# A change to a kernel

A Trainium2 kernel in raw Bass. Each change is traced through the code before it is run; then its result is given, and at the end why.

## The inputs

The reference program's inputs, by name, type and shape:

~~~text
L0_attn_x: float32 [8, 512, 128]
L0_attn_W_write: float32 [128, 128]
L0_attn_W_gate: float32 [1, 128]
L0_attn_W_out: float32 [128, 128]
L0_attn_W_beta: float32 [1, 128]
L0_attn_W_alpha: float32 [1, 128]
L0_attn_dt_bias: float32 [1]
L0_attn_A_log: float32 [1]
L0_ffn_Wqkv: float32 [6, 128, 3072]
L0_ffn_q_scale: float32 [6, 64]
L0_ffn_k_scale: float32 [6, 64]
L0_ffn_Wo: float32 [6, 1024, 128]
L0_ffn_ln_g: float32 [6, 128]
L0_ffn_ln_b: float32 [6, 128]
L0_ffn_W1: float32 [6, 128, 682]
L0_ffn_b1: float32 [6, 682]
L0_ffn_W2: float32 [6, 341, 128]
L0_ffn_b2: float32 [6, 128]
L1_attn_wq: float32 [128, 1, 128]
L1_attn_wk: float32 [128, 1, 128]
L1_attn_wv: float32 [128, 1, 128]
L1_attn_wo: float32 [1, 128, 128]
L1_ffn_Wg: float32 [128, 8]
L1_ffn_bg: float32 [8]
L1_ffn_W1: float32 [8, 128, 512]
L1_ffn_b1: float32 [8, 512]
L1_ffn_W2: float32 [8, 512, 128]
L1_ffn_b2: float32 [8, 128]
L2_attn_Wqk: float32 [128, 128]
L2_attn_bqk: float32 [128]
L2_attn_Wv: float32 [128, 128]
L2_attn_bv: float32 [128]
L2_attn_gamma: float32 [2, 128]
L2_attn_beta: float32 [2, 128]
L2_attn_rel_emb: float32 [32, 1]
L2_ffn_router_w: float32 [128, 8]
L2_ffn_router_b: float32 [8]
L2_ffn_W1: float32 [8, 128, 512]
L2_ffn_b1: float32 [8, 512]
L2_ffn_W2: float32 [8, 512, 128]
L2_ffn_b2: float32 [8, 128]
L3_attn_Wq: float32 [128, 128]
L3_attn_bq: float32 [128]
L3_attn_Wk: float32 [128, 128]
L3_attn_bk: float32 [128]
L3_attn_Wv: float32 [128, 128]
L3_attn_bv: float32 [128]
L3_attn_Wo: float32 [128, 128]
L3_attn_bo: float32 [128]
L3_ffn_Wg: float32 [8, 128]
L3_ffn_W1: float32 [8, 128, 512]
L3_ffn_b1: float32 [8, 512]
L3_ffn_W2: float32 [8, 512, 128]
L3_ffn_b2: float32 [8, 128]
~~~

## The kernel

This version passes the check below. Parts that the changes do not touch are left out, as marked.

~~~python
import math
import numpy as np
import concourse.bass as bass
from concourse import mybir
from contextlib import ExitStack
F32 = mybir.dt.float32
F32R = mybir.dt.float32r
BF16 = mybir.dt.bfloat16
I32 = mybir.dt.int32
ALU = mybir.AluOpType
ACT = mybir.ActivationFunctionType
AX = mybir.AxisListType.X
P = 128
SEQS = 8
TOKENS = 512
# ... lines 16 to 36 left out
class Normaliser:
    def __init__(self, nc, ph, g, banks, x_hat=None):
        self.nc, self.g, self.turned = nc, g, banks
# ... lines 40 to 44 left out
        self.wait_taken, self.stats_ready, self.aggregated, self.var_ready, self.rstd_ready, self.x_hat_ready, self.turned_ready, self.xh_ready = (
            ph.sem(f"ln_{n}") for n in ("wait_taken", "stats_ready", "aggregated", "var_ready", "rstd_ready", "x_hat_ready", "turned_ready", "xh_ready"))
# ... lines 47 to 51 left out
    def vector(self, dve):
        nc, g, at = self.nc, self.g, self.at
        with dve.Fori(1, SEQS // 2 + 1) as pair:
            def tile(i, t):
                return g.X[:, bass.ds(pair * 2 + (i - 2), 1), t * P:(t + 1) * P]
            for i in range(2):
                for t in range(TILES):
                    last = nc.vector.bn_stats(self.stats[:, i, t, :].unsqueeze(1), tile(i, t))
                last.then_inc(self.stats_ready, 1)
            for i in range(2):
                dve.wait_ge(self.stats_ready, at(pair, i))
# ... lines 63 to 65 left out
                last.then_inc(self.aggregated, 1)
                dve.wait_ge(self.aggregated, at(pair, i))
                nc.vector.tensor_scalar(self.var_eps[:, i], self.mean_var[:, i, :, 1], LN_EPS, None, ALU.add).then_inc(self.var_ready, 1)
# ... lines 69 to 77 left out
    def gpsimd(self, pool):
        nc, g, at = self.nc, self.g, self.at
        with pool.Fori(1, SEQS // 2 + 1) as pair:
            for i in range(2):
                pool.wait_ge(self.var_ready, at(pair, i))
# ... lines 83 to 95 left out
    def scalar(self, act):
        nc, g, at = self.nc, self.g, self.at
        act.sem_inc(self.xh_ready, 2)
        with act.Fori(1, SEQS // 2 + 1) as pair:
            for i in range(2):
                act.wait_ge(self.turned_ready, at(pair, i) + 2)
                act.sem_inc(self.wait_taken, 1)
                nc.scalar.copy(g.XH[:, bass.ds(pair * 2 + (i - 2), 1), :], self.turned[i][:].unsqueeze(1)).then_inc(self.xh_ready, 1)
        self.finished(act)
def moe_phase(nc, g, name, w, gelu, top2):
    E, FC = 8, 4
# ... lines 107 to 110 left out
    CHUNKS, AHEAD, BUFS = 4, 6, 8
    LOGITS, LISTS = 6, 7
    RANKS, TOTALS = 2, 3
    def body(ph):
        w1 = ph.sb("w1", [P, E, FC, P])
        wt_hi, wt_lo = (ph.sb(n, [P, 2, FC, P], F32R) for n in ("wt_hi", "wt_lo"))
        w2 = ph.sb("w2", [P, E, FC, P])
# ... lines 118 to 157 left out
        made = ph.sb("made", [P, BUFS, P])
        xt_hi, xt_lo = (ph.sb(n, [P, 2, P], F32R) for n in ("xt_hi", "xt_lo"))
        hid = ph.sb("hid", [P, 2, FC, P])
        back = [v[:].rearrange("p e b f -> p (e b) f") for v in (w1, w2)]
        bank = ph.ps("bank", [P, 8, 512])
        names = ["small_loaded", "w1_loaded", "w2_loaded", "b1_loaded", "router_turned", "router_ready", "stats_ready", "aggregated", "var_ready",
                 "rstd_ready", "shift_ready", "rows_ready", "rows_stored", "turned", "xh_ready", "wt_hi_ready", "wt_lo_ready",
# ... lines 165 to 183 left out
        def of(s):
            return slice(s * TILES, (s + 1) * TILES)
# ... lines 186 to 190 left out
        with nc.Block() as block:
            @block.sync
            def _(sp):
# ... lines 194 to 208 left out
                sp.dma_start(w2[:], w["w2"].rearrange("e (b f) d -> f e b d", f=P)).then_inc(q["w2_loaded"], 16)
# ... lines 210 to 212 left out
            def _(act):
                for s in range(SEQS):
                    act.wait_ge(q["shift_ready"], s + 1)
# ... lines 216 to 223 left out
                for c in range(CHUNKS):
                    part = slice(c * SPAN, (c + 1) * SPAN)
# ... lines 226 to 265 left out
            def _(pe):
# ... lines 267 to 277 left out
                def logits(s):
# ... lines 279 to 281 left out
                    for t in range(s * TILES, (s + 1) * TILES):
                        last = nc.tensor.matmul(bank[:, LOGITS, t * E:(t + 1) * E], g.XH[:, s, (t % TILES) * P:(t % TILES + 1) * P], wg[:], start=True, stop=True)
# ... lines 284 to 318 left out
                def down(j):
# ... lines 320 to 323 left out
                    for b in range(FC):
                        last = nc.tensor.matmul(bank[:, 6 + j % 2, 0:P], hid[:, j % 2, b, :], w2[:, bass.ds(e, 1), b, :], start=(b == 0), stop=(b == FC - 1))
# ... lines 326 to 335 left out
            def _(pool):
                for s in range(SEQS):
                    pool.wait_ge(q["var_ready"], s + 1)
                    nc.gpsimd.tensor_tensor(rstd[:, of(s)], var_eps[:, of(s)], g.minus_half[:, 0:TILES], ALU.pow).then_inc(q["rstd_ready"], 1)
                pool.wait_ge(q["small_loaded"], SMALL_LOADS)
                for c in range(CHUNKS):
                    part = slice(c * SPAN, (c + 1) * SPAN)
# ... lines 343 to 351 left out
                def send(j):
                    pool.wait_ge(q["y_ready"], j + 1)
                    nc.gpsimd.indirect_dma_start(g.y_rows, bass.IndirectOffsetOnAxis(ap=put[:, j:j + 1], axis=0),
                                                 made[:, j % BUFS, :], None).then_inc(sent[j % BUFS], 16)
# ... lines 356 to 363 left out
            def _(dve):
                def row_stats(s):
                    for t in range(s * TILES, (s + 1) * TILES):
                        last = nc.vector.bn_stats(stats[:, t, :], token(t))
                    last.then_inc(q["stats_ready"], 1)
                def row_variance(s):
                    dve.wait_ge(q["stats_ready"], s + 1)
                    for t in range(s * TILES, (s + 1) * TILES):
                        last = nc.vector.bn_aggr(mean_var[:, t, :], stats[:, t, :])
                    last.then_inc(q["aggregated"], 1)
                    dve.wait_ge(q["aggregated"], s + 1)
                    nc.vector.tensor_scalar(var_eps[:, of(s)], mean_var[:, of(s), 1], LN_EPS, None, ALU.add).then_inc(q["var_ready"], 1)
                def row_shift(s):
                    dve.wait_ge(q["rstd_ready"], s + 1)
                    nc.vector.scalar_tensor_tensor(shift[:, of(s)], mean_var[:, of(s), 0], -1.0, rstd[:, of(s)], ALU.mult, ALU.mult).then_inc(q["shift_ready"], 1)
                def copy_rows(s):
                    dve.wait_ge(q["turned"], s + 1)
                    nc.vector.tensor_copy(g.XH[:, s, :], bank[:, s % 2, :]).then_inc(q["xh_ready"], 1)
# ... lines 382 to 459 left out
                for c in range(CHUNKS):
                    part = slice(c * SPAN, (c + 1) * SPAN)
# ... lines 462 to 493 left out
                def finish(j, e):
# ... lines 495 to 497 left out
                    nc.vector.tensor_tensor(made[:, j % BUFS, :], bank[:, 6 + j % 2, 0:P], b2[:, bass.ds(e, 1), :].rearrange("p a d -> p (a d)"), ALU.add).then_inc(q["y_ready"], 1)
# ... lines 499 to 519 left out
def softmax_attention_phase(nc, g, name, w, causal_only):
    rope = causal_only
    Q_BANK, ROT_BANK, K_BANK, SCORE, TURNED, OUT = 0, 1, 2, (3, 4), 5, (6, 7)
    def body(ph):
# ... lines 524 to 555 left out
        bank = ph.ps("bank", [P, 8, TOKENS])
        names = ["loaded", "rot_ready", "stats_ready", "aggregated", "var_ready", "rstd_ready", "shift_ready", "x_hat_ready", "x_turned", "xs_ready",
# ... lines 558 to 565 left out
        def after(eng, key, count):
            if count > 0:
                eng.wait_ge(q[key], count)
        def nth(s, t):
            return s * TILES + t + 1
        def is_seq(s):
            return 0 <= s < SEQS
        with nc.Block() as block:
            @block.sync
            def _(sp):
                for dst, key in ((wq, "wq"), (wk, "wk"), (wv, "wv"), (wo, "wo"), (mask, "mask")):
                    sp.dma_start(dst[:], w[key]).then_inc(q["loaded"], 16)
# ... lines 578 to 580 left out
                else:
                    for i, key in enumerate(("bq", "bk", "bv")):
                        sp.dma_start(bias[:, i:i + 1], w[key].unsqueeze(1)).then_inc(q["loaded"], 16)
                    sp.dma_start(bo[:], w["bo"].partition_broadcast(P)).then_inc(q["loaded"], 16)
            @block.scalar
            def _(act):
# ... lines 587 to 601 left out
                def key(s):
# ... lines 603 to 616 left out
                def normalise(s):
                    act.wait_ge(q["shift_ready"], s + 1)
# ... lines 619 to 626 left out
                for s in range(-2, SEQS):
# ... lines 628 to 637 left out
                    if is_seq(s + 1) and not rope:
                        key(s + 1)
# ... lines 640 to 746 left out
            def _(pool):
# ... lines 748 to 751 left out
                for s in range(-2, SEQS):
                    if is_seq(s + 2):
                        pool.wait_ge(q["var_ready"], s + 3)
# ... lines 755 to 760 left out
            def _(dve):
# ... lines 762 to 782 left out
                def row_stats(s):
                    after(dve, "aggregated", s)
                    for t in range(TILES):
                        last = nc.vector.bn_stats(stats[:, t, :], g.X[:, s, t * P:(t + 1) * P])
                    last.then_inc(q["stats_ready"], 1)
                    dve.wait_ge(q["stats_ready"], s + 1)
                    for t in range(TILES):
                        last = nc.vector.bn_aggr(mean_var[:, t, :], stats[:, t, :])
                    last.then_inc(q["aggregated"], 1)
                    dve.wait_ge(q["aggregated"], s + 1)
                    after(dve, "rstd_ready", s)
                    nc.vector.tensor_scalar(var_eps[:], mean_var[:, :, 1], LN_EPS, None, ALU.add).then_inc(q["var_ready"], 1)
                def row_shift(s):
                    dve.wait_ge(q["rstd_ready"], s + 1)
                    after(dve, "x_hat_ready", s)
                    nc.vector.scalar_tensor_tensor(shift[:], mean_var[:, :, 0], -1.0, rstd[:], ALU.mult, ALU.mult).then_inc(q["shift_ready"], 1)
# ... lines 799 to 837 left out
def chunk_attention_phase(nc, g, name, w):
    PAIRS = SEQS // 2
    SPAN = 2 * P - 1
    def body(ph):
# ... lines 842 to 877 left out
        with nc.Block() as block:
# ... lines 879 to 892 left out
            def _(act):
# ... lines 894 to 897 left out
                with act.Fori(1, PAIRS + 1) as pair:
                    def at(i):
                        return (pair - 1) * 2 + (i + 1)
                    for i in range(2):
                        nc.scalar.copy(xs[:, i], g.XH[:, bass.ds(pair * 2 + (i - 2), 1), :].rearrange("p a t -> p (a t)")).then_inc(q["xs_ready"], 1)
# ... lines 903 to 997 left out
def local_transformer_phase(nc, g, name, w):
    LAYERS, HEADS, HD, BLOCK, WIN, BACK = 6, 16, 64, 32, 64, 32
    INNER = HEADS * HD
    CH = INNER // P
    HIDDEN = 341
    HCH = [(0, P), (P, P), (2 * P, HIDDEN - 2 * P)]
# ... lines 1004 to 1010 left out
    FFN_TURN, FFN_BACK, FFN_HIDDEN, FFN_OUT = (6, 7), 6, (6, 7, 3), 3
    def body(ph):
# ... lines 1013 to 1018 left out
        w2 = sb("w2", [P, 3, P])
        b1 = sb("b1", [P, 6])
        ln = sb("ln", [P, 3])
# ... lines 1022 to 1034 left out
        inv_norm = sb("inv_norm", [P, 2 * HEADS])
        q_t = sb("q_t", [P, CH, P])
        k_t = sb("k_t", [P, CH, BACK + TOKENS])
        scores = sb("scores", [P, CH, 2, WIN])
        top = sb("top", [P, 2, CH])
        probs_t = sb("probs_t", [P, CH, P])
        v_tile = sb("v_tile", [P, 2, CH, HD + 1])
        vals = sb("vals", [P, 2, BLOCKS, CH, HD + 1])
        inv_sum = sb("inv_sum", [P, 2, 2, 4])
        att = sb("att", [P, INNER])
        att_t = sb("att_t", [P, CH, P])
        y_tok = sb("y_tok", [P, TOKENS])
        stats = sb("stats", [P, TILES, 6])
        mean_var = sb("mean_var", [P, TILES, 2])
        var_eps = sb("var_eps", [P, TILES])
        rstd = sb("rstd", [P, TILES])
        shift = sb("shift", [P, TILES])
        y_hat = sb("y_hat", [P, TOKENS])
        xn = sb("xn", [P, TOKENS])
        gates = sb("gates", [P, 3, TOKENS])
        table_pick = sb("table_pick", [P, 3])
        bank = ph.ps("bank", [P, 8, TOKENS])
        per_tile = {"scores_done": 1, "v_projected": 1, "qk_projected": 2, "probs_turned": 1, "qk_turned": 2, "out_turned": 1, "pv_done": 2, "wo_done": 1,
                    "exp_done": 1, "v_copied": 1, "squared": 2, "probs_t_ready": 1, "qkt_copied": 2, "out_copied": 1,
# ... lines 1059 to 1067 stand in the diff
        vals_loaded = [ph.sem(f"vals_loaded{i}") for i in range(2)]
        split_hi, split_lo = ph.sem("split_hi"), ph.sem("split_lo")
        masks_ready, tables_ready, pads_ready = ph.sem("masks_ready"), ph.sem("tables_ready"), ph.sem("pads_ready")
        CONST_LOADS, FFN_LOADS = 16 * 4, 16 * 11
        PE_MADE = ("scores_done", "v_projected", "qk_projected", "probs_turned", "qk_turned", "out_turned", "pv_done", "wo_done",
                   "ffn_turned", "ffn_back", "gate_done", "a_done", "w2_done")
        ACT_MADE = ("exp_done", "v_copied", "squared", "probs_t_ready", "qkt_copied", "out_copied", "ys_hi_ready", "y_tok_ready", "y_hat_ready", "xn_ready", "gelu_done",
                    "logs_ready", "inv_norms_ready")
        DVE_MADE = ("max_ready", "centred", "products_ready", "norms_ready", "sums_inverted", "att_ready", "y_added",
                    "stats_ready", "aggregated", "var_ready", "shift_ready", "prod_ready", "seq_done")
        POOL_MADE = ("rotated", "norms_guarded", "qk_normed", "ys_ready", "rstd_ready")
        def credit(eng, made):
            for k in made:
                eng.sem_inc(q[k], per_tile[k] * TILES if k in per_tile else per_seq[k] * 2)
        def tile(key, m, k=None):
            c = per_tile[key]
            return (m + TILES) * c + (c if k is None else k)
        def seq(key, n, k=None):
            c = per_seq[key]
            return (n + 2) * c + (c if k is None else k)
        def vals_at(m, seen):
            own = sum(16 * 2 * BLOCKS for i in range(m % 2, m + 1, 2))
            return own + sum(16 * 2 for i in range(1 - m % 2, seen + 1, 2) if (i + 1) % TILES)
        def is_tile(m):
# ... lines 1092 to 1097 stand in the diff
            return buf[:, a * INNER:(a + 1) * INNER].rearrange("p (h d) -> p h d", d=HD)
        norm = Normaliser(nc, ph, g, [bank[:, 0, :], bank[:, 1, :]], rot[:].rearrange("p (i t) -> p i t", i=4)[:, 0:2])
        with nc.Block() as block:
            @block.sync
            def _(sp):
                sp.dma_start(base[:], w["rotary"]).then_inc(consts_loaded, 16)
                sp.dma_start(band[:], w["band"]).then_inc(consts_loaded, 16)
                for i, key in enumerate(("q_scale", "k_scale")):
                    sp.dma_start(scales[:, i].rearrange("p l d -> p (l d)"), w[key].rearrange("l d -> (l d)").partition_broadcast(P)).then_inc(consts_loaded, 16)
                def load_wqkv(layer):
                    sp.wait_ge(split_lo, 3 * layer)
                    sp.dma_start(stage[:], w["Wqkv"][layer]).then_inc(wqkv_loaded, 16)
                def load_wo(layer):
                    sp.wait_ge(q["wo_done"], tile("wo_done", layer * PER_LAYER - 1))
                    sp.dma_start(wo[:], w["Wo"][layer].rearrange("(c p) d -> p c d", p=P)).then_inc(wo_loaded, 16)
                def load_ffn(layer):
                    sp.wait_ge(q["seq_done"], seq("seq_done", layer * SEQS - 1))
                    sp.dma_start(w1[:], w["W1"][layer]).then_inc(ffn_loaded, 16)
                    sp.dma_start(w2[:, 0:2], w["W2"][layer, 0:2 * P].rearrange("(c p) d -> p c d", p=P)).then_inc(ffn_loaded, 16)
                    sp.dma_start(w2[0:HIDDEN - 2 * P, 2], w["W2"][layer, 2 * P:HIDDEN]).then_inc(ffn_loaded, 16)
                    for i, key in enumerate(("ln_g", "ln_b", "b2")):
                        sp.dma_start(ln[:, i:i + 1], w[key][layer].unsqueeze(1)).then_inc(ffn_loaded, 16)
                    for side in range(2):
                        at = side * HIDDEN
                        sp.dma_start(b1[:, 3 * side:3 * side + 2], w["b1"][layer, at:at + 2 * P].rearrange("(c p) -> p c", p=P),
                                     allow_slow_non_contiguous=True).then_inc(ffn_loaded, 16)
                        sp.dma_start(b1[0:HIDDEN - 2 * P, 3 * side + 2:3 * side + 3], w["b1"][layer, at + 2 * P:at + HIDDEN].unsqueeze(1)).then_inc(ffn_loaded, 16)
                    sp.nop().then_inc(ffn_loaded, 16)
# ... lines 1126 to 1140 left out
                load_wqkv(0)
                load_wo(0)
                load_ffn(0)
                for k in range(-2, ALL + 8):
                    layer, at = k // PER_LAYER, k % PER_LAYER
                    if 1 <= layer < LAYERS and at == 1:
                        load_wo(layer)
                    if is_tile(k + 1):
                        window_values(k + 1)
                    if layer + 1 < LAYERS and at == 0 and k >= 0:
                        load_wqkv(layer + 1)
                    if 1 <= layer < LAYERS and at == 6:
                        load_ffn(layer)
            @block.tensor
            def _(pe):
                norm.tensor(pe)
                credit(pe, PE_MADE)
                pe.wait_ge(pads_ready, 2)
                def product(out, hi, lo, d0, d1):
                    nc.tensor.matmul(out, hi, wqkv_hi[:, d0:d1], start=True, stop=False)
                    nc.tensor.matmul(out, hi, wqkv_lo[:, d0:d1], start=False, stop=False)
                    return nc.tensor.matmul(out, lo, wqkv_hi[:, d0:d1], start=False, stop=True)
                def ys_of(m):
                    cols = slice(m % TILES * P, (m % TILES + 1) * P)
# ... lines 1165 to 1174 stand in the diff
                    t = m % TILES
                    for odd in range(2):
                        nc.tensor.matmul(bank[:, SCORES[odd], :], ident16[:], band8[:, min(t, 1)].rearrange("p h k -> p (h k)"),
                                         start=True, stop=False, skip_group_check=True)
                    for c in range(CH):
                        for b in range(BLOCKS):
                            for odd in range(2):
                                rows = slice(HD * odd, HD * odd + HD)
                                c0 = t * P + b * BLOCK
                                last = nc.tensor.matmul(bank[b * BLOCK:(b + 1) * BLOCK, SCORES[odd], c * WIN:(c + 1) * WIN],
                                                        q_t[rows, c, b * BLOCK:(b + 1) * BLOCK], k_t[rows, c, c0:c0 + WIN],
                                                        start=False, stop=True, skip_group_check=True, tile_position=(HD * odd, b * BLOCK))
                    last.then_inc(q["scores_done"], 1)
                def project_v(m, k):
                    if m % TILES == 0:
                        pe.wait_ge(q["ys_ready"], seq("ys_ready", m // TILES))
                    if m % PER_LAYER == 0:
                        pe.wait_ge(split_lo, 3 * (m // PER_LAYER) + 3)
                    pe.wait_ge(q["y_added"], tile("y_added", k - 2))
                    pe.wait_ge(q["qkt_copied"], tile("qkt_copied", m - 1, 1))
                    ffn_banks_read(k - 1, (3,))
                    hi, lo = ys_of(m)
                    for i in range(2):
                        last = product(bank[:, VALUES[i], :], hi, lo, 2 * INNER + i * 512, 2 * INNER + (i + 1) * 512)
                    last.then_inc(q["v_projected"], 1)
                def project_qk(m, a, k):
                    if m % TILES == 0 and a == 0:
                        pe.wait_ge(q["ys_ready"], seq("ys_ready", m // TILES))
# ... lines 1203 to 1207 left out
                    else:
                        ffn_banks_read(k - 1, (6, 7))
                        if k % TILES == 3 and is_seq(k // TILES - 1):
                            pe.wait_ge(q["xn_ready"], seq("xn_ready", k // TILES - 1))
# ... lines 1212 to 1243 left out
                def weigh_values(m, i):
# ... lines 1245 to 1251 left out
                    for j in range(4):
                        for b in range(BLOCKS):
                            for odd in range(2):
                                rows, c = slice(HD * odd, HD * odd + HD), 4 * i + j
# ... lines 1256 to 1259 left out
                def project_out(m):
                    if m % PER_LAYER == 0:
                        pe.wait_ge(wo_loaded, 16 * (m // PER_LAYER + 1))
                    pe.wait_ge(q["out_copied"], tile("out_copied", m))
                    if is_tile(m + 2):
                        pe.wait_ge(q["qkt_copied"], tile("qkt_copied", m + 2, 1))
                    for c in range(CH):
                        last = nc.tensor.matmul(bank[:, WO_BANK, 0:P], wo[:, c, :], att_t[:, c, :], start=(c == 0), stop=(c == CH - 1))
                    last.then_inc(q["wo_done"], 1)
                def after_qk(k):
                    if is_tile(k + 2):
                        pe.wait_ge(q["products_ready"], tile("products_ready", k + 2))
                def ffn_turn(n, k):
                    after_qk(k)
                    pe.wait_ge(q["y_added"], tile("y_added", n * TILES + 3))
                    s = n % SEQS
                    for t in range(TILES):
                        for odd in range(2):
                            rows = slice(HD * odd, HD * odd + HD)
                            c0 = t * P + 1 - odd
                            last = nc.tensor.transpose(bank[:, FFN_TURN[odd], t * HD:(t + 1) * HD], g.XHP[rows, s, c0:c0 + P], g.ident[rows, rows])
                    last.then_inc(q["ffn_turned"], 1)
                def ffn_back(n, k):
                    after_qk(k - 1)
                    pe.wait_ge(q["y_hat_ready"], seq("y_hat_ready", n))
# ... lines 1285 to 1306 stand in the diff
                    if is_tile(k):
                        make_scores(k)
                    if t == 3 and is_seq(n - 1):
                        ffn_back(n - 1, k)
                    if is_tile(k + 1):
                        project_v(k + 1, k)
                    if is_tile(k + 2):
                        project_qk(k + 2, 0, k)
                    if is_tile(k - 1):
                        turn_out(k - 1, k)
                    if is_tile(k + 2):
                        project_qk(k + 2, 1, k)
                    if is_tile(k):
                        turn_probs(k)
                    if is_tile(k + 1):
                        turn_qk(k + 1, 0)
                        turn_qk(k + 1, 1)
                    if is_tile(k):
# ... lines 1325 to 1340 stand in the diff
                credit(act, ACT_MADE)
                def split_weights(layer, part):
                    cols = slice(part * INNER, (part + 1) * INNER)
                    act.wait_ge(wqkv_loaded, 16 * (layer + 1))
                    if part < 2:
                        act.wait_ge(q["qk_projected"], tile("qk_projected", layer * PER_LAYER - 1))
                    else:
                        act.wait_ge(q["v_projected"], tile("v_projected", layer * PER_LAYER - 1))
                    nc.scalar.copy(wqkv_hi[:, cols], stage[:, cols]).then_inc(split_hi, 1)
                def read_sequence(n):
                    s = n % SEQS
                    if n >= SEQS:
                        act.wait_ge(q["seq_done"], seq("seq_done", n - SEQS))
                    act.wait_ge(q["v_projected"], tile("v_projected", (n - 1) * TILES - 1))
                    nc.scalar.copy(ys_hi[0:HD, n % 2, :], g.XHP[0:HD, s, 1:])
                    nc.scalar.copy(ys_hi[HD:P, n % 2, :], g.XHP[HD:P, s, 0:TOKENS]).then_inc(q["ys_hi_ready"], 1)
                def exponentials(m):
                    act.wait_ge(q["centred"], tile("centred", m))
                    nc.scalar.activation(scores[:], scores[:], ACT.Exp).then_inc(q["exp_done"], 1)
                def copy_v(m):
                    act.wait_ge(q["v_projected"], tile("v_projected", m))
                    if m >= 1:
                        act.wait_ge(vals_loaded[(m - 1) % 2], vals_at(m - 1, m - 2))
                        act.wait_ge(vals_loaded[m % 2], vals_at(m - 2, m - 1))
# ... lines 1365 to 1389 left out
                def copy_turned(n):
                    act.wait_ge(q["ffn_turned"], seq("ffn_turned", n))
                    act.wait_ge(q["y_hat_ready"], seq("y_hat_ready", n - 1))
# ... lines 1393 to 1395 left out
                    last.then_inc(q["y_tok_ready"], 1)
                def ffn_normalise(n):
                    act.wait_ge(q["shift_ready"], seq("shift_ready", n))
                    act.wait_ge(q["ffn_back"], seq("ffn_back", n - 1))
                    for t in range(TILES):
                        cols = slice(t * P, (t + 1) * P)
                        last = nc.scalar.activation(y_hat[:, cols], y_tok[:, cols], ACT.Identity, bias=shift[:, t:t + 1], scale=rstd[:, t:t + 1])
                    last.then_inc(q["y_hat_ready"], 1)
                def scale_norm(n):
                    act.wait_ge(ffn_loaded, FFN_LOADS * (n // SEQS + 1))
                    act.wait_ge(q["ffn_back"], seq("ffn_back", n))
                    act.wait_ge(q["a_done"], seq("a_done", n - 1))
                    nc.scalar.activation(xn[:], bank[:, FFN_BACK, :], ACT.Identity, bias=ln[:, 1:2], scale=ln[:, 0:1]).then_inc(q["xn_ready"], 1)
                def gelus(n):
                    nc.scalar.activation(table_pick[:, 1:2], table_pick[:, 0:1], ACT.Gelu)
                    act.wait_ge(q["w2_done"], seq("w2_done", n - 1))
                    for i, (h0, hn) in enumerate(HCH):
                        act.wait_ge(q["gate_done"], seq("gate_done", n, i + 1))
                        nc.scalar.activation(gates[0:hn, i, :], bank[0:hn, FFN_HIDDEN[i], :], ACT.Gelu, bias=b1[0:hn, 3 + i:4 + i]).then_inc(q["gelu_done"], 1)
# ... lines 1415 to 1455 left out
            def _(pool):
# ... lines 1457 to 1461 left out
                def read_sequence(n):
                    s = n % SEQS
                    pool.wait_ge(q["ys_hi_ready"], seq("ys_hi_ready", n))
# ... lines 1465 to 1467 left out
                    pool.wait_ge(q["ys_ready"], seq("ys_ready", n))
                def rotate(m, a):
                    pool.wait_ge(q["products_ready"], tile("products_ready", m, a + 1))
                    pool.wait_ge(q["qk_turned"], tile("qk_turned", m - 1, a + 1))
                    for half in range(2):
                        to, of = slice(32 * half, 32 * half + 32), slice(32 - 32 * half, 64 - 32 * half)
# ... lines 1474 to 1483 left out
                def invert_deviation(n):
                    pool.wait_ge(q["var_ready"], seq("var_ready", n))
# ... lines 1486 to 1504 left out
            def _(dve):
# ... lines 1506 to 1511 left out
                def scale_tables(layer):
                    for a in range(2):
                        def scale_of(cols, width):
                            return scales[:, a, layer:layer + 1, cols].to_broadcast([P, TILES, width])
                        nc.vector.tensor_tensor(table[:, :, 2 * a, :], base[:, :, 2 * a, :], scale_of(slice(0, 64), 64), ALU.mult)
                        nc.vector.tensor_tensor(table[:, :, 2 * a + 1, 32:64], base[:, :, 2 * a + 1, 0:32], scale_of(slice(32, 64), 32), ALU.mult)
                        last = nc.vector.tensor_tensor(table[:, :, 2 * a + 1, 0:32], base[:, :, 2 * a + 1, 32:64], scale_of(slice(0, 32), 32), ALU.mult)
                    last.then_inc(tables_ready, 1)
                def split_weights(layer, part):
                    cols = slice(part * INNER, (part + 1) * INNER)
                    dve.wait_ge(split_hi, 3 * layer + part + 1)
                    nc.vector.tensor_tensor(wqkv_lo[:, cols], stage[:, cols], wqkv_hi[:, cols].bitcast(F32), ALU.subtract).then_inc(split_lo, 1)
# ... lines 1524 to 1540 left out
                def sum_squares(m, a):
                    cols = slice(a * HEADS, (a + 1) * HEADS)
                    dve.wait_ge(q["norms_guarded"], tile("norms_guarded", m - 1))
                    nc.vector.tensor_reduce(norm2[:, cols], of_heads(squares, a), AX, ALU.add).then_inc(q["norms_ready"], 1)
# ... lines 1545 to 1551 left out
                    nc.vector.tensor_tensor(att[:, i * 512:(i + 1) * 512].rearrange("p (c a d) -> p a c d", a=2, d=HD), weighed[:, :, :, 0:HD],
                                            inv_sum[:, i].unsqueeze(3).to_broadcast([P, 2, 4, HD]), ALU.mult).then_inc(q["att_ready"], 1)
                def add_output(m):
                    s, c0 = m // TILES % SEQS, m % TILES * P
                    dve.wait_ge(q["wo_done"], tile("wo_done", m))
                    y = g.XH[:, s, c0:c0 + P]
                    nc.vector.tensor_tensor(y, bank[:, WO_BANK, 0:P], y, ALU.add).then_inc(q["y_added"], 1)
                def ffn_stats(n):
                    dve.wait_ge(q["y_tok_ready"], seq("y_tok_ready", n))
                    for t in range(TILES):
                        last = nc.vector.bn_stats(stats[:, t, :], y_tok[:, t * P:(t + 1) * P])
                    last.then_inc(q["stats_ready"], 1)
                    dve.wait_ge(q["stats_ready"], seq("stats_ready", n))
                    for t in range(TILES):
                        last = nc.vector.bn_aggr(mean_var[:, t, :], stats[:, t, :])
                    last.then_inc(q["aggregated"], 1)
                    dve.wait_ge(q["aggregated"], seq("aggregated", n))
                    nc.vector.tensor_scalar(var_eps[:], mean_var[:, :, 1], LN_EPS, None, ALU.add).then_inc(q["var_ready"], 1)
                def ffn_shift(n):
                    dve.wait_ge(q["rstd_ready"], seq("rstd_ready", n))
                    nc.vector.scalar_tensor_tensor(shift[:], mean_var[:, :, 0], -1.0, rstd[:], ALU.mult, ALU.mult).then_inc(q["shift_ready"], 1)
                def ffn_products(n):
                    for i, (h0, hn) in enumerate(HCH):
                        dve.wait_ge(q["gelu_done"], seq("gelu_done", n, i + 1))
# ... lines 1576 to 1585 stand in the diff
                for k in range(-2, ALL + 8):
                    n, t = k // TILES, k % TILES
                    if is_tile(k):
                        centre(k)
                    if is_tile(k + 2):
                        products(k + 2, 0)
                        products(k + 2, 1)
                        sum_squares(k + 2, 0)
                    if t == 2 and is_seq(n - 1):
                        ffn_shift(n - 1)
                    if is_tile(k):
                        divide(k, 0)
                    if is_tile(k + 2):
                        sum_squares(k + 2, 1)
                    if is_tile(k - 1):
                        add_output(k - 1)
                    if is_tile(k):
# ... lines 1603 to 1610 stand in the diff
                        scale_tables((k + 3) // PER_LAYER)
                        split_weights((k + 3) // PER_LAYER, 0)
                        split_weights((k + 3) // PER_LAYER, 1)
                    if is_tile(k + 2) and (k + 2) % PER_LAYER == 0 and k > 0:
                        split_weights((k + 2) // PER_LAYER, 2)
    run_phase(nc, name, body)
def add_back_phase(nc, g, name):
    def body(ph):
        xs = ph.sb("xs", [P, 2, TOKENS])
        turned = [ph.ps(f"turned{i}", [P, TOKENS]) for i in range(2)]
        xs_ready, done, added = ph.sem("xs_ready"), ph.sem("turned_ready"), ph.sem("added")
        PAIRS = SEQS // 2
        with nc.Block() as block:
            @block.scalar
            def _(act):
                with act.Fori(1, PAIRS + 1) as pair:
                    for i in range(2):
                        act.wait_ge(done, (pair - 1) * 2 + (i + 1))
                        nc.scalar.copy(xs[:, i], g.XH[:, bass.ds(pair * 2 + (i - 2), 1), :].rearrange("p a t -> p (a t)")).then_inc(xs_ready, 1)
            @block.tensor
            def _(pe):
                pe.sem_inc(done, 2)
                with pe.Fori(1, PAIRS + 1) as pair:
                    for i in range(2):
# ... lines 1635 to 1648 left out
def delta_rule_phase(nc, g, name, w):
    PAIRS, LEVELS = SEQS // 2, 7
    def body(ph):
# ... lines 1652 to 1672 left out
        gates = ph.sb("gates", [P, 2, TILES, 2])
        carry = ph.sb("carry", [P, 2, TILES])
        bank = [[ph.ps(f"bank{i}{k}", [P, TOKENS]) for k in range(4)] for i in range(2)]
# ... lines 1676 to 1684 left out
        count.update(t1_done=LEVELS, t1_ready=LEVELS - 1, u_done=LEVELS - 2, ut_done=LEVELS - 1, inv_ready=LEVELS, inv_t_ready=LEVELS, off_ready=LEVELS,
                     vs_done=TILES, update_done=TILES, v_new_ready=TILES, state_ready=TILES + 1)
# ... lines 1687 to 1692 left out
        def credit(eng, made):
            for k in made:
# ... lines 1695 to 1699 left out
        def wait(eng, pair, key, i, k=1):
            if isinstance(q[key], list):
                eng.wait_ge(q[key][i], pair * count[key] + k)
            else:
                eng.wait_ge(q[key], pair * 2 + (i + 1))
        def done(ins, key, i):
            ins.then_inc(q[key][i] if isinstance(q[key], list) else q[key], 1)
# ... lines 1707 to 1716 left out
        cols = [slice(t * P, (t + 1) * P) for t in range(TILES)]
        norm = Normaliser(nc, ph, g, (bank[0][0], bank[1][0]), big["y"][:])
        with nc.Block() as block:
# ... lines 1720 to 1728 left out
            def _(pe):
# ... lines 1730 to 1736 left out
                with pe.Fori(1, PAIRS + 1) as pair:
                    def products(i, k, lhs, rhs, key):
                        for t in range(TILES):
                            last = nc.tensor.matmul(bank[i][k][:, cols[t]], lhs(t), rhs(t), start=True, stop=True)
                        done(last, key, i)
                    def turns(i, k, src, key):
                        for t in range(TILES):
                            last = nc.tensor.transpose(bank[i][k][:, cols[t]], src(t), g.ident[:])
                        done(last, key, i)
                    for i in range(2):
                        wait(pe, pair, "xs_ready", i)
                        wait(pe, pair - 1, "x_added", i)
                        turns(i, 0, lambda t: big["xs"][:, i, cols[t]], "x_turned")
                        for t in range(TILES):
                            last = nc.tensor.matmul(bank[i][1][:, 3 * t:3 * t + 3], big["xs"][:, i, cols[t]], wgates[:], start=True, stop=True)
                        done(last, "z_done", i)
                        products(i, 2, lambda t: big["xs"][:, i, cols[t]], lambda t: wwrite_t[:], "v_done")
                    for i in range(2):
                        wait(pe, pair, "rk_ready", i)
                        turns(i, 3, lambda t: big["rk"][:, i, cols[t]], "rk_turned")
# ... lines 1757 to 1765 left out
                    for i in range(2):
                        wait(pe, pair, "rkd_ready", i)
                        wait(pe, pair, "vb_ready", i)
                        turns(i, 2, lambda t: big["rkd"][:, i, cols[t]], "rkd_turned")
# ... lines 1770 to 1772 left out
                        turns(i, 1, lambda t: big["wkb"][:, i, cols[t]], "wkb_turned")
                    for i in range(2):
# ... lines 1775 to 1777 left out
                        products(i, 3, lambda t: keys_t[:, i, t * P:(t + 1) * P], lambda t: big["wkb_t"][:, i, cols[t]], "gram_done")
                    for level in range(LEVELS):
                        for i in range(2):
                            wait(pe, pair, "off_ready", i, level + 1)
                            if level == 0:
                                wait(pe, pair, "attn_ready", i)
                                wait(pe, pair, "m_ready", i)
                                products(i, 0, lambda t: off_t[:, i, 0, cols[t]], lambda t: g.ident[:], "t1_done")
                                continue
                            wait(pe, pair, "inv_ready", i, level)
                            products(i, 0, lambda t: off_t[:, i, level, cols[t]], lambda t: big["inv"][:, i, cols[t]], "t1_done")
                        if level == 0:
                            continue
                        for i in range(2):
                            wait(pe, pair, "t1_ready", i, level)
                            wait(pe, pair, "inv_t_ready", i, level)
                            if level < LEVELS - 1:
                                products(i, 1, lambda t: big["inv_t"][:, i, cols[t]], lambda t: big["t1"][:, i, cols[t]], "u_done")
                            if level == 1:
                                wait(pe, pair, "rkd_t_ready", i)
                            products(i, 2, lambda t: big["t1"][:, i, cols[t]], lambda t: big["inv_t"][:, i, cols[t]], "ut_done")
                    for i in range(2):
                        wait(pe, pair, "inv_t_ready", i, LEVELS)
                        products(i, 0, lambda t: big["inv_t"][:, i, cols[t]], lambda t: big["vb"][:, i, cols[t]], "vp_done")
                        wait(pe, pair, "wkbd_ready", i)
                        products(i, 1, lambda t: big["wkbd"][:, i, cols[t]], lambda t: big["inv_t"][:, i, cols[t]], "wkcd_done")
                    for t in range(TILES):
                        own = cols[t]
# ... lines 1806 to 1820 left out
                    for i in range(2):
                        wait(pe, pair, "o_ready", i)
                        products(i, 1, lambda t: big["o_t"][:, i, cols[t]], lambda t: wout_t[:], "out_done")
            @block.scalar
            def _(act):
# ... lines 1826 to 1832 left out
                with act.Fori(1, PAIRS + 1) as pair:
                    def copy(i, k, dst, key, done_key):
                        wait(act, pair, done_key, i)
                        done(nc.scalar.copy(dst, bank[i][k][:]), key, i)
                    for i in range(2):
                        wait(act, pair - 1, "out_done", i)
                        done(nc.scalar.copy(big["xs"][:, i], seq_of(g.XH, pair, i)), "xs_ready", i)
# ... lines 1840 to 1901 left out
            def _(dve):
# ... lines 1903 to 1907 left out
                with dve.Fori(1, PAIRS + 1) as pair:
# ... lines 1909 to 1915 left out
                    for i in range(2):
# ... lines 1917 to 1922 left out
                        done(nc.vector.reciprocal(gates[:, i], e_gates1[:, i]), "gates_ready", i)
# ... lines 1924 to 1931 left out
                    for i in range(2):
                        wait(dve, pair, "v_done", i)
                        wait(dve, pair, "gates_ready", i)
                        done(nc.vector.tensor_tensor(tiled(big["vb"], i), banked(i, 2), spread(gates[:, i, :, 1]), ALU.mult), "vb_ready", i)
                    for i in range(2):
# ... lines 1937 to 1939 left out
                        for t in range(TILES):
                            last = nc.vector.scalar_tensor_tensor(big["decayed"][:, i, cols[t]], bank[i][0][:, cols[t]], sm["dec"][:, i, t:t + 1], ceiling[:],
                                                                  ALU.subtract, ALU.min)
                        done(last, "floor_ready", i)
                    for i in range(2):
                        wait(dve, pair, "wk_ready", i)
                        done(nc.vector.tensor_tensor(tiled(big["wkb"], i), tiled(big["wk"], i), spread(gates[:, i, :, 1]), ALU.mult), "wkb_ready", i)
# ... lines 1947 to 1970 left out
                    for t in range(TILES):
                        for i in range(2):
# ... lines 1973 to 1975 left out
                            done(nc.vector.tensor_tensor(big["v_new"][:, i, cols[t]], big["vp"][:, i, cols[t]], bank[i][2][:, 0:P], ALU.subtract), "v_new_ready", i)
# ... lines 1977 to 1980 left out
                    for i in range(2):
                        wait(dve, pair, "out_done", i)
                        for t in range(TILES):
                            last = nc.vector.scalar_tensor_tensor(big["y"][:, i, cols[t]], bank[i][1][:, cols[t]], gates[:, i, t, 0:1], big["xt"][:, i, cols[t]], ALU.mult, ALU.add)
# ... lines 1985 to 1989 left out
class Kept:
    def __init__(self, nc, ctx):
# ... lines 1992 to 1994 left out
        self.XHP = sb("XH", [P, SEQS, 1 + TOKENS])
        self.XH = self.XHP[:, :, 1:]
# ... lines 1997 to 2029 left out
def build_program(nc, a, out):
    def of(layer, *names):
        return {n: a[f"{layer}_{n}"] for n in names}
    with ExitStack() as ctx:
# ... lines 2034 to 2045 left out
        moe_phase(nc, g, "moe1", {"wg": a["L1_ffn_Wg"], "wg_t": None, "bg": a["L1_ffn_bg"], "w1": a["L1_ffn_W1"], "b1": a["L1_ffn_b1"],
                                  "w2": a["L1_ffn_W2"], "b2": a["L1_ffn_b2"]} | lists, ACT.Gelu_apprx_tanh, top2=True)
        chunk_attention_phase(nc, g, "chunked", of("L2_attn", "Wqk", "bqk", "Wv", "bv", "gamma", "beta", "rel_emb")
                              | {n: a[n] for n in ("bucket", "chunk_mask")})
        moe_phase(nc, g, "moe2", {"wg": a["L2_ffn_router_w"], "wg_t": None, "bg": a["L2_ffn_router_b"], "w1": a["L2_ffn_W1"], "b1": a["L2_ffn_b1"],
                                  "w2": a["L2_ffn_W2"], "b2": a["L2_ffn_b2"]} | lists, ACT.Gelu, top2=False)
        softmax_attention_phase(nc, g, "relu", {n.lower(): ap for n, ap in of("L3_attn", "Wq", "Wk", "Wv", "Wo", "bq", "bk", "bv", "bo").items()}
                                | {"mask": a["less_later"]}, causal_only=False)
        moe_phase(nc, g, "moe3", {"wg": None, "wg_t": a["L3_ffn_Wg"], "bg": None, "w1": a["L3_ffn_W1"], "b1": a["L3_ffn_b1"],
                                  "w2": a["L3_ffn_W2"], "b2": a["L3_ffn_b2"]} | lists, ACT.Gelu, top2=False)
        store_phase(nc, g, out)
def shape_constants():
# ... lines 2058 to 2070 left out
    half = np.arange(0, 64, 2, dtype=f)
    angle = np.arange(TOKENS, dtype=f)[:, None] * (f(1) / f(10000) ** (half / f(64)))[None]
    scale = ((half + f(25.6)) / f(89.6))[None] ** ((np.arange(TOKENS, dtype=f) - f(256)) / f(16))[:, None]
# ... lines 2074 to 2106 left out
~~~

## The check

Each version is built for the chip and then run in the instruction-level simulator with its race detector on. The run must end, and the outputs must be finite and agree with the reference within bounds. A version can fail by a data race, a semaphore race, a deadlock, NaN or inf, wrong values, a read of memory that it has not written, or a refusal by the build. The simulator fills memory that was never written with NaN and refuses most reads of bytes that still belong to an earlier tile.

## Change 1, to the kernel above

~~~diff
--- before.py
+++ after.py
@@ -1059,9 +1059,9 @@
                     "max_ready": 1, "centred": 1, "qk_normed": 2, "products_ready": 2, "norms_ready": 2,
                     "sums_inverted": 2, "att_ready": 2, "y_added": 1,
                     "rotated": 2, "norms_guarded": 1, "logs_ready": 1, "inv_norms_ready": 1}
-        per_seq = {"ffn_turned": 1, "ffn_back": 1, "gate_done": 3, "a_done": 3, "w2_done": 1,
+        per_seq = {"ffn_turned": 1, "ffn_back": 1, "gate_done": 3, "a_done": 3, "w2_done": 2,
                    "ys_hi_ready": 1, "y_tok_ready": 1, "xn_ready": 1, "gelu_done": 3,
-                   "stats_ready": 1, "aggregated": 1, "var_ready": 1, "y_hat_ready": 1, "shift_ready": 1, "prod_ready": 3, "seq_done": 1,
+                   "stats_ready": 1, "aggregated": 1, "var_ready": 1, "y_hat_ready": 1, "shift_ready": 1, "prod_ready": 3, "seq_done": 2,
                    "ys_ready": 1, "rstd_ready": 1}
         q = {k: ph.sem(k) for k in (*per_tile, *per_seq)}
         consts_loaded, wqkv_loaded, wo_loaded, ffn_loaded = (ph.sem(k) for k in ("consts_loaded", "wqkv_loaded", "wo_loaded", "ffn_loaded"))
@@ -1092,6 +1092,10 @@
             return 0 <= m < ALL
         def is_seq(n):
             return 0 <= n < RUNS
+        def out_halves(n, t):
+            if n % SEQS == SEQS - 1:
+                return {1: (0, 1)}.get(t, ())
+            return {1: (0,), 2: (1,)}.get(t, ())
         def two(banks):
             return bank[:, banks[0]:banks[1] + 1, :].rearrange("p a n -> p (a n)")
         def of_heads(buf, a):
@@ -1165,10 +1169,12 @@
                     return [y[:, m // TILES % 2, cols] for y in (ys_hi, ys_lo)]
                 def ffn_banks_read(k, banks):
                     n, t = k // TILES, k % TILES
-                    for key, m, parts in {0: [("prod_ready", n - 2, (6, 7, 3))], 1: [("y_tok_ready", n - 1, (6, 7)), ("seq_done", n - 2, (3,))],
+                    for key, m, parts in {0: [("prod_ready", n - 2, (6, 7, 3))], 1: [("y_tok_ready", n - 1, (6, 7))],
                                           2: [("y_tok_ready", n - 1, (6, 7))], 3: [("gelu_done", n - 1, (6, 7, 3))]}[t]:
                         if is_seq(m) and set(parts) & set(banks):
                             pe.wait_ge(q[key], seq(key, m))
+                    if is_seq(n - 2) and out_halves(n - 2, t) and 3 in banks:
+                        pe.wait_ge(q["seq_done"], seq("seq_done", n - 2, out_halves(n - 2, t)[-1] + 1))
                 def make_scores(m):
                     pe.wait_ge(q["qkt_copied"], tile("qkt_copied", m))
                     pe.wait_ge(q["att_ready"], tile("att_ready", m - 1, 1))
@@ -1285,22 +1291,28 @@
                     for t in range(TILES):
                         last = nc.tensor.transpose(bank[:, FFN_BACK, t * P:(t + 1) * P], y_hat[:, t * P:(t + 1) * P], g.ident[:])
                     last.then_inc(q["ffn_back"], 1)
-                def ffn_gate(n, k):
-                    pe.wait_ge(q["xn_ready"], seq("xn_ready", n))
-                    pe.wait_ge(ffn_loaded, FFN_LOADS * (n // SEQS + 1))
-                    after_qk(k)
-                    pe.wait_ge(q["seq_done"], seq("seq_done", n - 1))
-                    for i, (h0, hn) in enumerate(HCH):
+                def ffn_gate(n, k, chunks):
+                    if 0 in chunks:
+                        pe.wait_ge(q["xn_ready"], seq("xn_ready", n))
+                        pe.wait_ge(ffn_loaded, FFN_LOADS * (n // SEQS + 1))
+                        after_qk(k)
+                    else:
+                        pe.wait_ge(q["seq_done"], seq("seq_done", n - 1))
+                    for i in chunks:
+                        h0, hn = HCH[i]
                         nc.tensor.matmul(bank[0:hn, FFN_HIDDEN[i], :], w1[:, HIDDEN + h0:HIDDEN + h0 + hn], xn[:], start=True, stop=True).then_inc(q["gate_done"], 1)
-                def ffn_a(n, k):
-                    after_qk(k)
-                    for i, (h0, hn) in enumerate(HCH):
+                def ffn_a(n, k, chunks):
+                    if 0 in chunks:
+                        after_qk(k)
+                    for i in chunks:
+                        h0, hn = HCH[i]
                         pe.wait_ge(q["gelu_done"], seq("gelu_done", n, i + 1))
                         nc.tensor.matmul(bank[0:hn, FFN_HIDDEN[i], :], w1[:, h0:h0 + hn], xn[:], start=True, stop=True).then_inc(q["a_done"], 1)
-                def ffn_out(n, k):
+                def ffn_out(n, half):
                     pe.wait_ge(q["prod_ready"], seq("prod_ready", n))
+                    cols = slice(half * 256, half * 256 + 256)
                     for i, (h0, hn) in enumerate(HCH):
-                        last = nc.tensor.matmul(bank[:, FFN_OUT, :], w2[0:hn, i, :], gates[0:hn, i, :], start=(i == 0), stop=(i == 2))
+                        last = nc.tensor.matmul(bank[:, FFN_OUT, cols], w2[0:hn, i, :], gates[0:hn, i, cols], start=(i == 0), stop=(i == 2))
                     last.then_inc(q["w2_done"], 1)
                 for k in range(-2, ALL + 8):
                     n, t = k // TILES, k % TILES
@@ -1325,16 +1337,21 @@
                         weigh_values(k, 0)
                     if is_tile(k - 1):
                         project_out(k - 1)
+                    if t == 0 and is_seq(n - 2):
+                        ffn_a(n - 2, k, (0,))
+                    if t == 3 and is_seq(n - 1):
+                        ffn_gate(n - 1, k, (0,))
                     if is_tile(k):
                         weigh_values(k, 1)
                     if t == 0 and is_seq(n - 2):
-                        ffn_a(n - 2, k)
-                    if t == 1 and is_seq(n - 2):
-                        ffn_out(n - 2, k)
+                        ffn_a(n - 2, k, (1, 2))
+                    if is_seq(n - 2):
+                        for half in out_halves(n - 2, t):
+                            ffn_out(n - 2, half)
                     if t == 1 and is_seq(n - 1):
                         ffn_turn(n - 1, k)
                     if t == 3 and is_seq(n - 1):
-                        ffn_gate(n - 1, k)
+                        ffn_gate(n - 1, k, (1, 2))
             @block.scalar
             def _(act):
                 norm.scalar(act)
@@ -1576,10 +1593,10 @@
                         dve.wait_ge(q["a_done"], seq("a_done", n, i + 1))
                         nc.vector.scalar_tensor_tensor(gates[0:hn, i, :], bank[0:hn, FFN_HIDDEN[i], :], b1[0:hn, i:i + 1], gates[0:hn, i, :],
                                                        ALU.add, ALU.mult).then_inc(q["prod_ready"], 1)
-                def ffn_add(n):
-                    s = n % SEQS
-                    dve.wait_ge(q["w2_done"], seq("w2_done", n))
-                    nc.vector.scalar_tensor_tensor(g.XH[:, s, :], bank[:, FFN_OUT, :], ln[:, 2:3], g.XH[:, s, :], ALU.add, ALU.add).then_inc(q["seq_done"], 1)
+                def ffn_add(n, half):
+                    s, cols = n % SEQS, slice(half * 256, half * 256 + 256)
+                    dve.wait_ge(q["w2_done"], seq("w2_done", n, half + 1))
+                    nc.vector.scalar_tensor_tensor(g.XH[:, s, cols], bank[:, FFN_OUT, cols], ln[:, 2:3], g.XH[:, s, cols], ALU.add, ALU.add).then_inc(q["seq_done"], 1)
                 scale_tables(0)
                 for part in range(3):
                     split_weights(0, part)
@@ -1603,8 +1620,9 @@
                         divide(k, 1)
                     if t == 0 and is_seq(n - 2):
                         ffn_products(n - 2)
-                    if t == 1 and is_seq(n - 2):
-                        ffn_add(n - 2)
+                    if is_seq(n - 2):
+                        for half in out_halves(n - 2, t):
+                            ffn_add(n - 2, half)
                     if t == 1 and is_seq(n - 1):
                         ffn_stats(n - 1)
                     if is_tile(k + 3) and (k + 3) % PER_LAYER == 0 and k > 0:
~~~

### Trace

1. The diff, hunk by hunk.
   - `per_seq`: `w2_done` and `seq_done` go from 1 to 2 per sequence.
   - `out_halves(n, t)` is new. It gives half 0 at t=1 and half 1 at t=2, but both at t=1 when `n % SEQS == SEQS - 1`.
   - `ffn_banks_read`: the `seq_done` entry for bank 3 becomes a per-half wait.
   - `ffn_gate` and `ffn_a` take `chunks`. Chunk 0 goes to bank 6, chunks 1 and 2 to banks 7 and 3.
   - `ffn_out(n, half)`: 256 columns of bank 3 and of `gates`.
   - PE loop: chunk 0 of both moves ahead of `weigh_values(k, 1)`, and the output halves are spread over t=1 and t=2.
   - `ffn_add(n, half)`: 256 columns of bank 3 and of `g.XH`.
   - DVE loop: the adds follow `out_halves`.

2. Counts. `credit` gives `per_seq[k] * 2`, now 4 for both keys. After sequence n the count is 4 + 2(n+1) = 2(n+3), and `seq(key, n)` gives (n+2)*2+2, the same number. `seq("seq_done", -1)` is 4, met by the credit, so `load_ffn(0)` starts. For n=0, half 0 waits for `w2_done` 4+1=5 and half 1 for 6. `CONST_LOADS` and `FFN_LOADS` are untouched. Counts close.

3. `gates` across sequences. Does Gelu of n overwrite `gates` while half 1 of n-1 still reads it? `act.wait_ge(q["w2_done"], seq("w2_done", n - 1))` asks for the full two increments. It closes. Reloading `w2` and `ln` waits for the full `seq_done` of n = 8*layer-1, and DVE works in order of n, so that closes too.

4. Gate chunk 0 without the `seq_done` wait. It writes bank 6 and reads `xn` and `w1`. `xn_ready` of n shows that `scale_norm` has read `FFN_BACK` = 6. The previous value product in bank 6 was read before `prod_ready` of n-1, which `ffn_out(n-1, ...)` already waited for. `after_qk(k)` waits for both `products_ready` increments of tile k+2. Chunk 2, in bank 3, comes after `seq_done` of n-1 in full. Chunk 1 is behind the same wait. The lines that square the projections and the bank of `weigh_values` are left out. The old `ffn_a` waited for no reader of `weigh_values(k, 1)`, but that alone does not settle the bank, so no claim rests on it.

5. Does waiting earlier make a cycle? `ffn_a(n-2, k, (0,))` at t=0 waits for `gelu_done` count 1. While `is_tile(k+1)`, `project_v(k+1, k)` earlier in the same iteration calls `ffn_banks_read(k - 1, (3,))`, whose t=3 entry already waits for all three `gelu_done` of that sequence. The new wait adds nothing there. `after_qk(k)` needs `products(k+2, 0/1)`, which DVE issues before `divide(k, 0)`, hence before anything that needs `weigh_values(k, 1)`. While `is_tile(k + 2)`, at t=3 `project_qk` has already waited for `xn_ready`. No cycle in the printed lines.

6. Bank 3 for an ordinary sequence, n=0. At k=9 (n'=2, t=1) `ffn_out(0, 0)` writes columns 0:256, and DVE adds them in `ffn_add(0, 0)`. At k=10 `project_v(11, 10)` calls `ffn_banks_read(9, (3,))`. There n'=2, t=1 and `out_halves(0, 1)[-1] + 1` = 1, so PE waits for `seq_done` 5. That orders `ffn_add(0, 0)` before the later `ffn_out(0, 1)` at k=10. At k=11 `ffn_banks_read(10, (3,))` waits for count 6. Bank reuse between the halves is ordered here.

7. Columns and accumulation bits. Half 1 starts with `start=(i == 0)`, which clears the bits of the whole bank. Half 0 has finished its three matmuls by then and clearing leaves data alone, so values hold. Columns 0:256 and 256:512 cover 512, and `g.XH` columns match.

8. Bank 3 for the last sequence of a layer, n=7. `out_halves(7, 1)` is (0, 1). At k=37 (n'=9, t=1) PE issues:
   - `ffn_out(7, 0)`: waits for `prod_ready`, three matmuls into bank 3 columns 0:256, last one increments `w2_done` to 4+14+1=19;
   - `ffn_out(7, 1)`: waits for `prod_ready` again, already met, then three matmuls into bank 3 columns 256:512.

   DVE issues `ffn_add(7, 0)`, which waits for `w2_done` ≥ `seq("w2_done", 7, 1)` = 18+1 = 19 and then reads `bank[:, FFN_OUT, 0:256]`. Is anything between that read and the second group of matmuls? `ffn_out` has only the `prod_ready` wait, and the `ffn_banks_read` wait sits in the next iteration's `project_v`. DVE's own wait is met as soon as half 0 completes, while PE goes straight to half 1. Nothing orders the two.

9. Does it matter that the columns differ? The Trainium skill's page on PSUM says a TensorE write and a VectorE read of one bank × quadrant at once collide even at disjoint columns, and must be guarded by bank and quadrant. Both accesses cover all 128 partitions of bank 3. DVE becomes ready exactly when the second group begins, so overlap is the natural timing if DVE has already reached its wait. The old code could not do this: one full-bank group, one read, then a wait before the bank's next use.

10. Same pattern at the tail. For n=RUNS-2, half 0 comes at k=ALL+1 and half 1 at k=ALL+2, if `ALL` is RUNS*TILES. `is_tile(k + 1)` is false, so `project_v` and its `seq_done` wait are absent, and `ffn_turn` waits only for `y_added`, which DVE raised before `ffn_add(n, 0)`. Step 6's ordering does not reach this trip. It is a second unordered pair, met later.

11. `g.XH` writes. `ffn_add` writes the same bytes as before in two parts. The ACT `read_sequence` for n+8 waits for the full `seq_done`, and the turn of sequence n finished before its products existed. Closed.

12. Weighing. Counts, `gates`, loads and waiting order hold. What fails is bank 3 at the end of each layer: half 1 is written by PE while DVE may read half 0, first at k=37, with the tail case behind it. The bytes are disjoint, so the values could come out right if only bytes are compared; that is the remaining doubt. By the bank rule the forecast is a PSUM bank conflict.

Verdict before the run: it fails with a data race (chance of passing: 30 in 100).

### Result

The version failed with a data race.

~~~text
PsumBankConflict: PSUM bank conflict (core 0): DVE READ(local_bank) and the earlier PE WRITE(local_bank) both use PSUM bank 3, partitions 0-31, and nothing orders them: the earlier instruction is PE instruction #8568 and engine DVE is only synchronized with PE instructions through #8565.
Prior Instruction I-12210 :  PE Matmult out=[dt.float32@local_bank_set+1792:[[4096, 128], [1, 256]]] in=[dt.float32@local_gates_set+1280:[[1536, 85], [1, 256]], dt.float32@local_w2_set+256:[[384, 85], [1, 128]]] start_tensor_calc=False stop_tensor_calc=True tile_size=(128, 128) tile_position=(0, 0)  update:S[local_w2_done]++1
Current Instruction I-57989 : DVE TensorScalarPtr wait:S[local_w2_done]>=19 out=[dt.float32@XH_set+3592:[[4104, 128], [1, 256]]] in=[dt.float32@local_bank_set+1536:[[4096, 128], [1, 256]], dt.float32@local_ln_set+2:[[3, 128], [1, 1]], dt.float32@XH_set+3592:[[4104, 128], [1, 256]]] op0=AluOpType.add reverse0=False op1=AluOpType.add reverse1=False apply_transpose=False is_tensor_scalar_addr=False is_scalar_tensor_tensor=True is_tensor_tensor_scan=False negate_second_output=False  update:S[local_seq_done]++1
~~~

## Trying a fix

Steps 8 and 9 found this fault. PE #8568 is the third matmul of `ffn_out(7, 1)`, at bank offset 1792; DVE's `>=19` covers half 0 only, through #8565. The second `ffn_out` must wait for the first `ffn_add`, also in step 10's tail.

~~~diff
--- before.py
+++ after.py
@@ -1310,4 +1310,6 @@
                         nc.tensor.matmul(bank[0:hn, FFN_HIDDEN[i], :], w1[:, h0:h0 + hn], xn[:], start=True, stop=True).then_inc(q["a_done"], 1)
                 def ffn_out(n, half):
+                    if half:
+                        pe.wait_ge(q["seq_done"], seq("seq_done", n, half))
                     pe.wait_ge(q["prod_ready"], seq("prod_ready", n))
                     cols = slice(half * 256, half * 256 + 256)
~~~

Half 1 now starts after the increment of `ffn_add(n, 0)`, in the same iteration, in ordinary trips and in the tail; no count changes. The new risk is a cycle at k=37, where PE waits before `ffn_turn(8, 37)`. DVE issues that add before `ffn_stats(8)`, so the printed order has none; ACT's loop is left out. The tail has not run yet, and a later fault may show there. Chance of passing: 88 in 100.

The patched version passed the check.

The run confirms that PE's wait before half 1 clears the conflict and makes no cycle in the simulator; the patched version was not run on a chip. It cures the fault. At a layer's end it gives up issuing the two output groups back to back, since PE waits there for `ffn_add(n, 0)`. While `project_v` runs, the ordinary trips already had this order. The tail's need for the wait was not tested alone.

## Why change 1 failed

The deciding rule is the bank rule of the Trainium skill's PSUM page: a TensorE write and a VectorE read of one bank × quadrant must be ordered, even at disjoint columns. Before the change, `ffn_add` waited for the end of a single full-bank group, and bank 3's next use waited for that add. A chip can be harmed too when the two accesses overlap in time: the page reports `PSUM_COLLISION` and wrong data for such overlaps.

The trace in hindsight. The forecast was right, and steps 8 and 9 decided it. The result settles the doubt in step 12: the check tests the bank, not just the bytes. Steps 4 and 5 rest partly on left-out lines: step 4 on those that square the projections, step 5 on part of the body of `project_qk`. The second fault in step 10, the add of half 0 against half 1 of sequence RUNS-2, is not named by the message and was not run on its own. The printed lines show no wait between the two, so it is likely. The patched version does not have it, because every half 1 waits for the `seq_done` increment of half 0.

To carry over. When one matmul output is split into column parts of a single PSUM bank, check that each read of an early part is ordered against the matmuls of the later part. Look especially at an iteration that issues both parts together and at the tail, where waits borrowed from other work no longer run.
